# A change to a kernel

A Trainium2 kernel in raw Bass. Each change is traced through the code before it is run; then its result is given, and at the end why.

## The inputs

From the reference program:

~~~python
kernel_name = 'mk_rec_standalone_d1_rec_r8_82b683'
~~~

The reference program's inputs, by name, type and shape:

~~~text
r_x_num: float32 [512, 13]
r_x_cat: int32 [512, 26]
L0_rec_bias: float32 [1]
L0_rec_w_num: float32 [13, 1]
L0_rec_lin_cat: float32 [26, 12500, 1]
L0_rec_v_num: float32 [13, 64]
L0_rec_v_cat: float32 [26, 12500, 64]
L0_rec_W1: float32 [1677, 1024]
L0_rec_b1: float32 [1024]
L0_rec_W2: float32 [1024, 512]
L0_rec_b2: float32 [512]
L0_rec_W3: float32 [512, 256]
L0_rec_b3: float32 [256]
L0_rec_Wo: float32 [256, 1]
L0_rec_bo: float32 [1]
~~~

## The kernel

This version passes the check below. Parts that the changes do not touch are left out, as marked.

~~~python
from contextlib import ExitStack
from functools import partial
import concourse.bass as bass
from concourse import mybir
P = 128
F32 = mybir.dt.float32
F32R = mybir.dt.float32r
BF16 = mybir.dt.bfloat16
I32 = mybir.dt.int32
U8 = mybir.dt.uint8
ALU = mybir.AluOpType
ACT = mybir.ActivationFunctionType
AX = mybir.AxisListType
NUM = 13
FIELDS, VOCAB, K = 26, 12500, 64
ROW = K + 1
ROW_BYTES = 4 * ROW
BATCH = 512
TILES = BATCH // P
LAST = TILES - 1
H1, H2, H3 = 1024, 512, 256
CHUNKS = FIELDS * K // P
GROUPS = (CHUNKS + 1) // 2
HALF = 512
QUARTER = 256
STACK = 32
NV = K + 2
NW0, NV0, NX0 = 0, H1, H1 + NV
NSEL0 = NX0 + BATCH
NCOLS = NSEL0 + P
NROWS = 16
NPARTS = [slice(0, 544), slice(544, NX0), slice(NX0, NCOLS)]
W1_ITEMS, W2_ITEMS, W3_ITEMS = CHUNKS, (H1 // P) * H2 // H1, (H2 // P) * H3 // H1
ITEMS = W1_ITEMS + W2_ITEMS + W3_ITEMS
RING = 4
BIAS_SLOT = 2
SHARED = W1_ITEMS + 1
SLOTS = 3
LATE_CHUNK = CHUNKS - 2
LATE = [(2, 2 * LATE_CHUNK + 1), (2, 2 * LATE_CHUNK), (3, 2 * LATE_CHUNK + 1)]
LATE_TILES = [2, 3]
SP_SHARE = [P, 80, 96]
SP_ROWS = sum(SP_SHARE)
LATE_ROWS = [(i, p) for i, n in enumerate(SP_SHARE) for p in range(n)]
LATE_ROWS += [(i, p) for i, n in enumerate(SP_SHARE) for p in range(n, P)]
SLOW_ROWS = [3, 5]
ACT_HIGH = [(n // CHUNKS, n % CHUNKS) for n in range(CHUNKS + 4)]
ACT_HIGH += [(t, 0) for t in range(2, TILES)] + [(LAST, CHUNKS - 2), (LAST, CHUNKS - 1)]
DVE_HIGH = [(t, c) for t in range(TILES) for c in range(CHUNKS) if (t, c) not in ACT_HIGH]
LATE_FIELDS = [2 * LATE_CHUNK, 2 * LATE_CHUNK + 1]
def chunks_of(j):
    return 2 * j, min(2 * j + 2, CHUNKS)
def deepfm_kernel(nc, x_cat, late_cat, table, late_tables, numeric, row_consts, bias_rows, weights, out):
    with ExitStack() as ctx:
        def sb(name, shape, dt=F32):
            return ctx.enter_context(nc.sbuf_tensor(name, shape, dt))
        def ps(name, shape):
            return ctx.enter_context(nc.psum_tensor(name, shape, F32))
        def sem(name):
            return ctx.enter_context(nc.semaphore(name))
        cat = sb("cat", [P, TILES, FIELDS], I32)
        field_base = sb("field_base", [P, TILES, FIELDS], I32)
        rows = sb("rows", [P, TILES, FIELDS], I32)
        g = sb("g", [P, CHUNKS + len(LATE_TILES), 2 * ROW])
        late_cols = sb("late_cols", [1, len(LATE_ROWS)], I32)
        ident = sb("ident", [P, P])
        ident_r = sb("ident_r", [P, P], F32R)
        w_hi = sb("w_hi", [P, ITEMS, H1], F32R)
        w_lo = sb("w_lo", [P, ITEMS, H1], F32R)
        raw = sb("raw", [P, RING, H1])
        out_rows = raw[0:LAST, 0, 0:P]
        out_last = raw[0:1, 0, P:2 * P]
        biases = raw[:, BIAS_SLOT, 0:H2 + H3]
        biased3 = raw[:, (BIAS_SLOT + 1) % RING, 0:H3]
        num_r = sb("num_r", [P, NCOLS], F32R)
        consts = sb("consts", [P, H3 + 2])
        v_sq = sb("v_sq", [STACK, 1])
        x_hi = sb("x_hi", [P, SLOTS, P], F32R)
        x_lo = sb("x_lo", [P, SLOTS, P], F32R)
        h1t_hi = sb("h1t_hi", [P, H1 // P, P], F32R)
        h1t_lo = sb("h1t_lo", [P, H1 // P, P], F32R)
        h2t_hi = sb("h2t_hi", [P, H2 // P, P], F32R)
        h2t_lo = sb("h2t_lo", [P, H2 // P, P], F32R)
        junk_sq = sb("junk_sq", [P, 2 * P], BF16)
        junk_h3 = sb("junk_h3", [P, H3], BF16)
        junk_fm = junk_h3[:, 0:K]
        field_sum = sb("field_sum", [P, 2, GROUPS, ROW])
        sq_sum = sb("sq_sum", [P, 2, GROUPS])
        num_terms = sb("num_terms", [P, TILES, NV + 2])
        lin_const = sb("lin_const", [P, 1])
        num_sq_half = sb("num_sq_half", [P, TILES])
        s_vec = sb("s_vec", [P, ROW])
        s_all = sb("s_all", [P, ROW])
        fm_a = sb("fm_a", [P, 1])
        fm_b = sb("fm_b", [P, 1])
        fm_c = sb("fm_c", [P, 1])
        fm = sb("fm", [P, TILES])
        deep = sb("deep", [P, TILES])
        totals = sb("totals", [P, LAST])
        hidden = sb("hidden", [P, NCOLS])
        h1 = hidden[:, 0:H1]
        h2 = hidden[:, H1:H1 + H2]
        x_sq = hidden[0:STACK, NX0:NX0 + BATCH]
        sums_flat = field_sum[:, :, :, :].rearrange("p t j v -> p (t j v)")
        late_wrap = sums_flat[0:1, 0:len(LATE_ROWS)]
        wrap = sums_flat[:, GROUPS * ROW:GROUPS * ROW + TILES * FIELDS]
        acc1 = [ps(f"acc1_{i}", [P, HALF]) for i in range(2)]
        xt_ps = [ps(f"xt_ps{i}", [P, HALF]) for i in range(2)]
        ht_ps = [ps(f"ht_ps{i}", [P, HALF]) for i in range(2)]
        acc2 = ps("acc2", [P, HALF])
        acc3 = ps("acc3", [P, HALF])
        twin_ps = [ht_ps[0], ht_ps[1], acc2]
        act_twins = [ht_ps[1], acc2]
        quarter_ps = [ht_ps[0], ht_ps[1], xt_ps[1], acc1[0]]
        cat_in = [sem(f"cat_in{i}") for i in range(2)]
        late_cat_in = sem("late_cat_in")
        late_step = sem("late_step")
        late_ready = sem("late_ready")
        late_in = [sem(f"late_in{i}") for i in range(len(LATE))]
        late_pool_in = sem("late_pool_in")
        num_in = sem("num_in")
        consts_in = sem("consts_in")
        biases_in = sem("biases_in")
        raw_in = [sem(f"raw_in{i}") for i in range(RING)]
        rows_in = [sem(f"rows_in{c}") for c in range(CHUNKS)]
        base_made = sem("base_made")
        zeros_made = sem("zeros_made")
        num_zeroed = sem("num_zeroed")
        ident_made = sem("ident_made")
        ident_r_made = sem("ident_r_made")
        index_step = sem("index_step")
        rows_ready = sem("rows_ready")
        hi_made = sem("hi_made")
        twin_made = sem("twin_made")
        act_twin_made = sem("act_twin_made")
        lo_made = sem("lo_made")
        num_hi_made = sem("num_hi_made")
        num_lo_made = sem("num_lo_made")
        squares_made = sem("squares_made")
        num_ps = sem("num_ps")
        num_step = sem("num_step")
        xt_done = sem("xt_done")
        xhi_act = sem("xhi_act")
        xhi_dve = sem("xhi_dve")
        xlo_done = sem("xlo_done")
        l1_done = sem("l1_done")
        l1_half0 = sem("l1_half0")
        squared = sem("squared")
        summed = sem("summed")
        relu1a = sem("relu1a")
        relu1b = sem("relu1b")
        h1t_done = sem("h1t_done")
        h1hi_done = sem("h1hi_done")
# ... lines 154 to 161 left out
        fm_step = sem("fm_step")
        fm_done = sem("fm_done")
        acc3_free = sem("acc3_free")
        bias3_added = sem("bias3_added")
        deep_done = sem("deep_done")
        totals_made = sem("totals_made")
        row_turned = sem("row_turned")
        result_done = sem("result_done")
        stored = sem("stored")
        block = ctx.enter_context(nc.Block())
        def quarter(q):
            return slice(q * QUARTER, (q + 1) * QUARTER)
        def xt(n):
            return xt_ps[n % 2][:, 0:P]
        def xt_rows(n, count):
            return xt_ps[n % 2][0:count, P:2 * P]
        def is_late(t, c):
            return t in LATE_TILES and c == LATE_CHUNK
        def slot_of(t, c):
            return CHUNKS + LATE_TILES.index(t) if is_late(t, c) else c
        def slots_of(t, j):
            c0, c1 = chunks_of(j)
            return slice(c0, slot_of(t, c1 - 1) + 1, max(1, slot_of(t, c1 - 1) - c0))
        def embeddings(t, j):
            return g[:, slots_of(t, j), 1:1 + 2 * K]
        def linear(t, j):
            return g[:, slots_of(t, j), 0:2 * ROW:2 * ROW - 1]
        def x_high_made(eng, t, c):
            if (t, c) in ACT_HIGH:
                eng.wait_ge(xhi_act, ACT_HIGH.index((t, c)) + 1)
            else:
                eng.wait_ge(xhi_dve, DVE_HIGH.index((t, c)) + 1)
        def chunk_landed(eng, t, c):
            if is_late(t, c):
                for i, (tile, _) in enumerate(LATE):
                    if tile == t:
                        eng.wait_ge(late_in[i], 16 * P)
                if t == LAST:
                    eng.wait_ge(late_pool_in, 16)
            else:
                eng.wait_ge(rows_in[c], 32 * (t + 1))
        def late_numbers(eng, n0, count):
            numbers = [eng.alloc_register(f"late{n}") for n in range(n0, n0 + count)]
            eng.load(numbers, late_cols[0:1, n0:n0 + count])
            return numbers
        def late_row(eng, n, number):
            i, p = LATE_ROWS[n]
            tile, field = LATE[i]
            a = field % 2
            where = bass.ds(eng.snap(number, donate=True), ROW_BYTES)
            to = g[p:p + 1, CHUNKS + LATE_TILES.index(tile), a * ROW:(a + 1) * ROW]
            eng.dma_start(to.bitcast(U8), late_bytes[field][:, where]).then_inc(late_in[i], 16)
            eng.free_register(number)
        late_bytes = {f: late_tables[f].rearrange("v k -> (v k)").bitcast(U8).rearrange("(a b) -> a b", a=1)
                      for f in LATE_FIELDS}
        @block.sync
        def _(sp):
            by_tile = x_cat.rearrange("(t p) f -> p t f", p=P)
            sp.dma_start(cat[:, 0, :], x_cat[0:P, :]).then_inc(cat_in[0], 16)
            sp.dma_start(late_cols[:, :], late_cat).then_inc(late_cat_in, 16)
            sp.dma_start(raw[:, 0, :], weights[0]).then_inc(raw_in[0], 16)
            sp.dma_start(raw[:, 1, :], weights[1]).then_inc(raw_in[1], 16)
            sp.dma_start(raw[:, 2, :], weights[2]).then_inc(raw_in[2], 16)
            sp.dma_start(cat[:, 1:TILES, :], by_tile[:, 1:TILES, :]).then_inc(cat_in[1], 16)
            sp.dma_start(raw[:, 3, :], weights[3]).then_inc(raw_in[3], 16)
            sp.wait_ge(late_ready, 1)
            for n0 in range(0, SP_ROWS, STACK):
                for k, number in enumerate(late_numbers(sp, n0, min(STACK, SP_ROWS - n0))):
                    late_row(sp, n0 + k, number)
            by_rows = out.rearrange("(t b) o -> t (b o)", b=P)
            sp.wait_ge(result_done, 1)
            sp.dma_start(by_rows[0:LAST, :], out_rows).then_inc(stored, 16)
            sp.wait_ge(result_done, 2)
            sp.dma_start(by_rows[LAST:TILES, :], out_last).then_inc(stored, 16)
            sp.wait_ge(stored, 32)
        @block.gpsimd
        def _(pool):
            pool.iota(field_base[:, :, :], [[0, TILES], [VOCAB, FIELDS]], base=0,
                      channel_multiplier=0).then_inc(base_made, 1)
            pool.memset(ident[:, :], 0.0).then_inc(zeros_made, 1)
            pool.wait_ge(zeros_made, 1)
            pool.affine_select(out=ident[:, :], in_=ident[:, :], compare_op=ALU.not_equal, fill=1.0,
                               base=0, pattern=[[-1, P]], channel_multiplier=1).then_inc(ident_made, 1)
            for t in range(TILES):
                if t < 2:
                    pool.wait_ge(rows_ready, t + 1)
                for c in range(CHUNKS):
                    late = is_late(t, c)
                    if t > 0 and not late:
                        pool.wait_ge(xt_done, (t - 1) * CHUNKS + c + 1)
                        if c % 2 == 0:
                            pool.wait_ge(squared, (t - 1) * GROUPS + c // 2 + 1)
                            pool.wait_ge(summed, 2 * ((t - 1) * GROUPS + c // 2 + 1))
                    for a in range(2):
                        if late and (t, 2 * c + a) in LATE:
                            continue
                        pool.indirect_dma_start(
                            g[:, slot_of(t, c), a * ROW:(a + 1) * ROW], None, table,
                            bass.IndirectOffsetOnAxis(rows[:, t, 2 * c + a:2 * c + a + 1], 0))\
                            .then_inc(late_pool_in if late else rows_in[c], 16)
        @block.scalar
        def _(act):
            def weight(i):
                act.wait_ge(lo_made, 2 * (i - RING + 1))
                act.dma_start(raw[:, i % RING, :], weights[i]).then_inc(raw_in[i % RING], 16)
            def numeric_stacks(k0, k1):
                for k in range(k0, k1):
                    n = NSEL0 if k == 1 else NCOLS
                    act.dma_start(hidden[k * STACK:k * STACK + NROWS, 0:n], numeric[:, 0:n])\
                      .then_inc(num_in, 16)
            def high_part(i):
                act.wait_ge(raw_in[i % RING], 16 * (i // RING + 1))
                act.activation(w_hi[:, i, :], raw[:, i % RING, :], ACT.Copy).then_inc(hi_made, 1)
                if i >= SHARED:
                    act.wait_ge(lo_made, 2 * i - 2)
                    act.activation(act_twins[i % 2][:, :].bitcast(F32R), raw[:, i % RING, HALF:H1], ACT.Copy)\
                       .then_inc(act_twin_made, 1)
            def x_high(t, c):
                n = t * CHUNKS + c
                if n >= SLOTS:
                    act.wait_ge(l1_done, n - SLOTS + 1)
                act.wait_ge(xt_done, n + 1)
                act.activation(x_hi[:, n % SLOTS, :], xt(n), ACT.Copy).then_inc(xhi_act, 1)
            def squares(t, j):
                c0, c1 = chunks_of(j)
                for c in range(c0, c1):
                    chunk_landed(act, t, c)
                if j == 0 and t >= 2:
                    act.wait_ge(fm_done, t - 1)
                if t * GROUPS + j > 0:
                    act.wait_ge(squared, t * GROUPS + j)
                act.activation(junk_sq[:, 0:(c1 - c0) * P], embeddings(t, j), ACT.Square,
                               accum_out=sq_sum[:, t % 2, j:j + 1]).then_inc(squared, 1)
            def numeric_high(part):
                act.wait_ge(num_in, 48)
                act.activation(num_r[:, NPARTS[part]], hidden[:, NPARTS[part]], ACT.Copy)\
                   .then_inc(num_hi_made, 1)
            def numeric_squares():
                act.activation(junk_h3[0:STACK, 0:K], hidden[0:STACK, NV0:NV0 + K], ACT.Square,
                               accum_out=v_sq[:, :]).then_inc(squares_made, 1)
                act.wait_ge(num_hi_made, len(NPARTS))
                act.activation(x_sq, x_sq, ACT.Square).then_inc(squares_made, 1)
            def hidden1_relu(t):
                act.wait_ge(l1_half0, t + 1)
                act.activation(h1[:, 0:HALF], acc1[0][:, :], ACT.Relu).then_inc(relu1a, 1)
            def hidden1_high(t, a):
                act.wait_ge(h1t_done, 2 * t + a + 1)
                act.activation(h1t_hi[:, 4 * a:4 * a + 4, :], ht_ps[a][:, :], ACT.Copy)\
                   .then_inc(h1hi_done, 1)
            def hidden2_high(t):
                act.wait_ge(h2t_done, t + 1)
                act.activation(h2t_hi[:, :, :], ht_ps[0][:, :], ACT.Relu).then_inc(h2hi_done, 1)
            act.wait_ge(ident_made, 1)
            act.activation(ident_r[:, :], ident[:, :], ACT.Copy).then_inc(ident_r_made, 1)
            high_part(0)
            high_part(1)
            for c in range(CHUNKS):
                x_high(0, c)
                weight(c + RING)
                if c + 2 <= W1_ITEMS + 1:
                    high_part(c + 2)
                if c == 4:
                    act.wait_ge(num_zeroed, 1)
                    numeric_stacks(0, 1)
                if c == 5:
                    numeric_stacks(1, 3)
                if c == 6:
                    act.dma_start(consts[:, :], row_consts).then_inc(consts_in, 16)
                if c % 2 or c == CHUNKS - 1:
                    squares(0, c // 2)
                if 7 <= c <= 9:
                    numeric_high(c - 7)
                if c == 10:
                    numeric_squares()
            def numbers_by_act(n0, count):
                return iter(enumerate(late_numbers(act, n0, count), n0))
            def rows_by_act(numbers, count):
                for _ in range(count):
                    n, number = next(numbers)
                    late_row(act, n, number)
            hidden1_relu(0)
            x_high(1, 0)
            weight(17)
            high_part(15)
            x_high(1, 1)
            squares(1, 0)
            high_part(16)
            x_high(1, 2)
            high_part(17)
            x_high(1, 3)
            act.wait_ge(lo_made, 2 * (ITEMS - RING + BIAS_SLOT - ITEMS % RING + 1))
            act.dma_start(biases, bias_rows).then_inc(biases_in, 16)
            squares(1, 1)
            hidden1_high(0, 0)
            hidden1_high(0, 1)
            numbers = numbers_by_act(SP_ROWS, 24)
            squares(1, 2)
            rows_by_act(numbers, 4)
            squares(1, 3)
            hidden2_high(0)
            rows_by_act(numbers, 6)
            squares(1, 4)
            rows_by_act(numbers, 7)
            squares(1, 5)
            rows_by_act(numbers, 7)
            squares(1, 6)
            hidden1_relu(1)
            x_high(2, 0)
            hidden1_high(1, 0)
            hidden1_high(1, 1)
            numbers = numbers_by_act(SP_ROWS + 24, 24)
            squares(2, 0)
            rows_by_act(numbers, 4)
            hidden2_high(1)
            rows_by_act(numbers, 8)
            squares(2, 1)
            rows_by_act(numbers, 8)
            squares(2, 2)
            rows_by_act(numbers, 4)
            squares(2, 3)
            numbers = numbers_by_act(SP_ROWS + 48, 32)
            rows_by_act(numbers, 4)
            squares(2, 4)
            rows_by_act(numbers, 5)
            squares(2, 5)
            rows_by_act(numbers, 5)
            squares(2, 6)
            hidden1_relu(2)
            x_high(3, 0)
            hidden1_high(2, 0)
            hidden1_high(2, 1)
            rows_by_act(numbers, 3)
            squares(3, 0)
            hidden2_high(2)
            rows_by_act(numbers, 5)
            squares(3, 1)
            rows_by_act(numbers, 5)
            squares(3, 2)
            rows_by_act(numbers, 5)
            squares(3, 3)
            squares(3, 4)
            x_high(3, 11)
            squares(3, 5)
            x_high(3, 12)
            squares(3, 6)
            act.wait_ge(l1_half0, TILES)
            for q in range(2):
                act.activation(h1[:, quarter(q)], acc1[0][:, quarter(q)], ACT.Relu).then_inc(relu1a, 1)
            for q in range(4):
                act.wait_ge(h1t_done, 2 * LAST + q + 1)
                act.activation(h1t_hi[:, 2 * q:2 * q + 2, :], quarter_ps[q][:, 0:QUARTER], ACT.Copy)\
                   .then_inc(h1hi_done, 1)
            act.wait_ge(l2_done, TILES)
            act.activation(hidden[:, H1:H1 + QUARTER], acc2[:, 0:QUARTER], ACT.Relu).then_inc(relu2, 1)
            for a in range(2):
                act.wait_ge(h2t_done, TILES + a)
                act.activation(h2t_hi[:, 2 * a:2 * a + 2, :], ht_ps[a][:, 0:2 * P], ACT.Copy)\
                   .then_inc(h2hi_done, 1)
        @block.vector
        def _(dve):
            flat = cat[:, :, :].rearrange("p t f -> p (t f)")
            all_rows = rows[:, :, :].rearrange("p t f -> p (t f)")
            base = field_base[:, :, :].rearrange("p t f -> p (t f)")
            def row_numbers(cols, step):
                dve.tensor_scalar(wrap[:, cols], flat[:, cols], 0.0, float(VOCAB), ALU.is_lt, ALU.mult)\
                   .then_inc(index_step, 1)
                dve.wait_ge(index_step, step + 1)
                dve.scalar_tensor_tensor(wrap[:, cols], flat[:, cols], -float(VOCAB), wrap[:, cols],
                                         ALU.max, ALU.add).then_inc(index_step, 1)
                dve.wait_ge(index_step, step + 2)
                dve.wait_ge(base_made, 1)
                dve.scalar_tensor_tensor(all_rows[:, cols], wrap[:, cols], float(VOCAB - 1), base[:, cols],
                                         ALU.min, ALU.add).then_inc(rows_ready, 1)
            def late_row_numbers():
                dve.wait_ge(late_cat_in, 16)
                dve.tensor_scalar(late_wrap, late_cols[:, :], 0.0, float(VOCAB), ALU.is_lt, ALU.mult)\
                   .then_inc(late_step, 1)
                dve.wait_ge(late_step, 1)
                dve.scalar_tensor_tensor(late_wrap, late_cols[:, :], -float(VOCAB), late_wrap,
                                         ALU.max, ALU.add).then_inc(late_step, 1)
                dve.wait_ge(late_step, 2)
                dve.tensor_scalar(late_cols[:, :], late_wrap, float(VOCAB - 1), float(ROW_BYTES),
                                  ALU.min, ALU.mult).then_inc(late_ready, 1)
            def low_part(d):
                i, cols = d // 2, slice(d % 2 * HALF, (d % 2 + 1) * HALF)
# ... lines 447 to 449 left out
                elif d % 2 == 0:
                    dve.wait_ge(twin_made, 2 * SHARED + i - SHARED + 1)
                    twin = ht_ps[0]
                else:
                    dve.wait_ge(act_twin_made, i - SHARED + 1)
                    twin = act_twins[i % 2]
                dve.tensor_tensor(w_lo[:, i, cols], raw[:, i % RING, cols], twin[:, :],
                                  ALU.subtract).then_inc(lo_made, 1)
            def numeric_low(part, rows_, cols):
                dve.wait_ge(num_hi_made, part + 1)
                tile = num_r[rows_, cols]
                dve.tensor_tensor(tile, hidden[rows_, cols], tile.bitcast(F32), ALU.subtract)\
                   .then_inc(num_lo_made, 1)
            def numeric_terms():
                dve.wait_ge(num_ps, TILES)
                terms = acc3[:, 0:TILES * (NV + 2)].rearrange("p (t v) -> p t v", t=TILES)
                dve.tensor_copy(num_terms[:, :, 0:NV + 1], terms[:, :, 0:NV + 1])\
                   .then_inc(acc3_free, 1)
                dve.wait_ge(consts_in, 16)
                dve.tensor_tensor(lin_const[:, :], consts[:, H3:H3 + 1], consts[:, H3 + 1:H3 + 2],
                                  ALU.add).then_inc(num_step, 1)
                dve.wait_ge(acc3_free, 1)
                dve.wait_ge(num_step, 1)
                dve.tensor_scalar(num_sq_half[:, :], num_terms[:, :, NV], -0.5, lin_const[:, :],
                                  ALU.mult, ALU.add).then_inc(num_step, 1)
                dve.wait_ge(num_step, 2)
                dve.tensor_tensor(num_terms[:, :, K], num_terms[:, :, K], num_sq_half[:, :],
                                  ALU.add).then_inc(num_step, 1)
            def x_low(t, c):
                n = t * CHUNKS + c
                if (t, c) in DVE_HIGH:
                    dve.wait_ge(l1_done, n - SLOTS + 1)
                    dve.wait_ge(xt_done, n + 1)
                    dve.tensor_copy(x_hi[:, n % SLOTS, :], xt(n)).then_inc(xhi_dve, 1)
                x_high_made(dve, t, c)
                dve.tensor_tensor(x_lo[:, n % SLOTS, :], xt(n), x_hi[:, n % SLOTS, :].bitcast(F32),
                                  ALU.subtract).then_inc(xlo_done, 1)
            def sums(t, j):
                for c in range(*chunks_of(j)):
                    chunk_landed(dve, t, c)
                dve.tensor_reduce(field_sum[:, t % 2, j, 0:K],
                                  embeddings(t, j).rearrange("p c (a k) -> p k c a", a=2),
                                  AX.XY, ALU.add).then_inc(summed, 1)
                dve.tensor_reduce(field_sum[:, t % 2, j, K:ROW], linear(t, j), AX.XY, ALU.add)\
                   .then_inc(summed, 1)
            def hidden1_relu(t):
                dve.wait_ge(l1_done, (t + 1) * CHUNKS)
                dve.tensor_scalar(h1[:, HALF:H1], acc1[1][:, :], 0.0, None, ALU.max).then_inc(relu1b, 1)
            def hidden1_low(t, a):
                dve.wait_ge(h1hi_done, 2 * t + a + 1)
                dve.tensor_tensor(h1t_lo[:, 4 * a:4 * a + 4, :],
                                  ht_ps[a][:, :].rearrange("p (c b) -> p c b", b=P),
                                  h1t_hi[:, 4 * a:4 * a + 4, :].bitcast(F32), ALU.subtract)\
                   .then_inc(h1lo_done, 1)
            def hidden2_bias(t):
                dve.wait_ge(l2_done, t + 1)
                dve.wait_ge(biases_in, 16)
                dve.tensor_tensor(h2, acc2[:, :], biases[:, 0:H2], ALU.add).then_inc(relu2, 1)
            def hidden2_low(t):
                dve.wait_ge(h2hi_done, t + 1)
                dve.scalar_tensor_tensor(h2t_lo[:, :, :], ht_ps[0][:, :].rearrange("p (c b) -> p c b", b=P),
                                         0.0, h2t_hi[:, :, :].bitcast(F32), ALU.max, ALU.subtract)\
                   .then_inc(h2lo_done, 1)
            def field_sums(t):
                dve.wait_ge(summed, 2 * (t + 1) * GROUPS)
                dve.tensor_reduce(s_vec[:, :], field_sum[:, t % 2, :, :].rearrange("p j k -> p k j"), AX.X,
                                  ALU.add).then_inc(fm_step, 1)
            def all_sums(t):
                dve.wait_ge(fm_step, 5 * t + 1)
                dve.tensor_tensor(s_all[:, :], s_vec[:, :], num_terms[:, t, 0:ROW], ALU.add)\
                   .then_inc(fm_step, 1)
                dve.wait_ge(squared, (t + 1) * GROUPS)
                dve.tensor_reduce(fm_b[:, :], sq_sum[:, t % 2, :], AX.X, ALU.add).then_inc(fm_step, 1)
            def interactions(t):
                dve.wait_ge(fm_step, 5 * t + 3)
                dve.tensor_tensor_reduce(junk_fm, s_all[:, 0:K], s_all[:, 0:K], 0.5, 0.0,
                                         ALU.mult, ALU.add, fm_a[:, :]).then_inc(fm_step, 1)
                dve.scalar_tensor_tensor(fm_c[:, :], fm_b[:, :], -0.5, s_all[:, K:ROW],
                                         ALU.mult, ALU.add).then_inc(fm_step, 1)
                dve.wait_ge(fm_step, 5 * t + 5)
                dve.tensor_tensor(fm[:, t:t + 1], fm_c[:, :], fm_a[:, :], ALU.add).then_inc(fm_done, 1)
            def deep_sum(t):
                dve.wait_ge(l3_done, t + 1)
                h3 = acc3[:, 0:H3]
                if t < LAST:
                    dve.tensor_tensor(biased3, h3, biases[:, H2:H2 + H3], ALU.add).then_inc(bias3_added, 1)
                    dve.wait_ge(bias3_added, t + 1)
                    h3 = biased3
                dve.scalar_tensor_tensor(junk_h3[:, :], h3, 0.0, consts[:, 0:H3],
                                         ALU.max, ALU.mult, accum_out=deep[:, t:t + 1])\
                   .then_inc(deep_done, 1)
            def first_totals():
                dve.wait_ge(fm_done, LAST)
                dve.wait_ge(deep_done, LAST)
                dve.tensor_tensor(totals[:, :], fm[:, 0:LAST], deep[:, 0:LAST], ALU.add)\
                   .then_inc(totals_made, 1)
            def first_rows(n):
                dve.wait_ge(row_turned, 1)
                dve.tensor_copy(out_rows, xt_rows(n, LAST)).then_inc(result_done, 1)
            def last_row(n):
                dve.wait_ge(row_turned, 2)
                dve.tensor_copy(out_last, xt_rows(n, 1)).then_inc(result_done, 1)
            dve.wait_ge(cat_in[0], 16)
            row_numbers(slice(0, FIELDS), 0)
            late_row_numbers()
            dve.memset(hidden[:, :], 0.0).then_inc(num_zeroed, 1)
            low_part(0)
            low_part(1)
            for c in range(CHUNKS):
                x_low(0, c)
                if c == 2:
                    dve.wait_ge(cat_in[1], 16)
                    row_numbers(slice(FIELDS, TILES * FIELDS), 2)
                low_part(2 * c + 2)
                low_part(2 * c + 3)
# ... lines 565 to 665 left out
        def _(pe):
            halves = [(acc1[a], slice(a * HALF, (a + 1) * HALF)) for a in range(2)]
            pick = num_r[:, NSEL0:NCOLS]
            def twin(i):
                pe.wait_ge(hi_made, i + 1)
                if i >= SHARED:
                    pe.wait_ge(lo_made, 2 * i if i == SHARED else 2 * i - 1)
                    pe.matmul(ht_ps[0][:, :], ident_r[:, :], w_hi[:, i, 0:HALF], start=True, stop=True)\
                        .then_inc(twin_made, 1)
                    return
                for a in range(2):
                    d = 2 * i + a
# ... lines 678 to 681 left out
            def turn_rows(t, c):
                n = t * CHUNKS + c
                if n >= 2:
                    pe.wait_ge(xlo_done, n - 1)
                chunk_landed(pe, t, c)
                pe.transpose(xt(n), g[:, slot_of(t, c), 1:1 + P], ident[:, :]).then_inc(xt_done, 1)
            def first_step(t, turn=None):
                n = t * CHUNKS
                x_high_made(pe, t, 0)
                for a, relu in enumerate((relu1a, relu1b)):
                    acc, w = halves[a]
                    pe.wait_ge(relu, t)
# ... lines 694 to 703 left out
            def layer1_a(t, c):
                n = t * CHUNKS + c
                x_high_made(pe, t, c)
                for acc, w in halves:
                    pe.matmul(acc[:, :], x_hi[:, n % SLOTS, :], w_hi[:, c, w], start=(c == 0), stop=False)
            def layer1_b(t, c):
                n = t * CHUNKS + c
                if t == 0:
                    pe.wait_ge(lo_made, 2 * (c + 1))
                for acc, w in halves:
                    pe.matmul(acc[:, :], x_hi[:, n % SLOTS, :], w_lo[:, c, w], start=False, stop=False)
                pe.wait_ge(xlo_done, n + 1)
                for acc, w in halves:
                    mm = pe.matmul(acc[:, :], x_lo[:, n % SLOTS, :], w_hi[:, c, w], start=False, stop=False)
                mm.then_inc(l1_done, 1)
            def layer1_last(t):
# ... lines 720 to 723 left out
                x_high_made(pe, t, c)
                for a, (acc, w) in enumerate(halves):
                    pe.matmul(acc[:, :], x_hi[:, n % SLOTS, :], w_hi[:, c, w], start=False, stop=False)
                    pe.matmul(acc[:, :], x_hi[:, n % SLOTS, :], w_lo[:, c, w], start=False, stop=False)
                    if a == 0:
                        pe.wait_ge(xlo_done, n + 1)
                    pe.matmul(acc[:, :], x_lo[:, n % SLOTS, :], w_hi[:, c, w], start=False, stop=True)\
                        .then_inc(l1_half0 if a == 0 else l1_done, 1)
            def layer1_numeric(t):
                for acc, w in halves:
                    pe.matmul(acc[:, :], num_r[:, NX0 + t * P:NX0 + (t + 1) * P], num_r[:, w],
                              start=False, stop=False)
            def step(t, c):
                layer1_a(t, c)
                turn_rows(t, c + 1)
                layer1_b(t, c)
            def numeric_terms(t):
                at = t * (NV + 2)
                pe.matmul(acc3[:, at:at + NV], num_r[:, NX0 + t * P:NX0 + (t + 1) * P],
                          num_r[:, NV0:NV0 + NV], start=True, stop=True)
                pe.matmul(acc3[:, at + NV:at + NV + 1], x_sq[:, t * P:(t + 1) * P], v_sq[:, :],
                          start=True, stop=True).then_inc(num_ps, 1)
            def turn_hidden1(t, a):
                pe.wait_ge((relu1a, relu1b)[a], t + 1)
                if t == 0:
                    pe.wait_ge(lo_made, 2 * ITEMS)
                elif a == 0:
                    pe.wait_ge(h2lo_done, t)
                else:
                    pe.wait_ge(h1lo_done, 2 * t)
                for c in range(4):
                    mm = pe.transpose(ht_ps[a][:, c * P:(c + 1) * P],
                                      h1[:, a * HALF + c * P:a * HALF + (c + 1) * P], ident[:, :])
                mm.then_inc(h1t_done, 1)
            def layer2(t, half):
                chunks = [(c, W1_ITEMS + c // 2, slice(c % 2 * H2, (c % 2 + 1) * H2))
                          for c in range(4 * half, 4 * half + 4)]
                if half == 0 and t > 0:
                    pe.wait_ge(relu2, t)
                pe.wait_ge(h1hi_done, 2 * t + half + 1)
# ... lines 764 to 772 left out
            def turn_hidden2(t):
                pe.wait_ge(relu2, t + 1)
                pe.wait_ge(h1lo_done, 2 * t + 1)
                for c in range(4):
                    mm = pe.transpose(ht_ps[0][:, c * P:(c + 1) * P], h2[:, c * P:(c + 1) * P],
                                      ident[:, :])
                mm.then_inc(h2t_done, 1)
            i3 = W1_ITEMS + W2_ITEMS
            def layer3_high(chunks, first=False):
                for c in chunks:
                    w = slice(c * H3, (c + 1) * H3)
                    pe.matmul(acc3[:, 0:H3], h2t_hi[:, c, :], w_hi[:, i3, w], start=(first and c == 0),
                              stop=False)
                    pe.matmul(acc3[:, 0:H3], h2t_hi[:, c, :], w_lo[:, i3, w], start=False, stop=False)
            def layer3_low(chunks, last):
                for c in chunks:
                    mm = pe.matmul(acc3[:, 0:H3], h2t_lo[:, c, :], w_hi[:, i3, c * H3:(c + 1) * H3],
                                   start=False, stop=(last and c == H2 // P - 1))
                return mm
            def layer3(t):
                if t == 0:
                    pe.wait_ge(acc3_free, 1)
                else:
                    pe.wait_ge(deep_done, t)
                pe.wait_ge(h2hi_done, t + 1)
                layer3_high(range(4), True)
                pe.wait_ge(h2lo_done, t + 1)
                layer3_low(range(4), True).then_inc(l3_done, 1)
            def first_rows(n):
                pe.wait_ge(totals_made, 1)
                pe.matmul(xt_rows(n, LAST), totals[:, :], ident[:, :], start=True, stop=True)\
                    .then_inc(row_turned, 1)
            def last_row(n):
                pe.wait_ge(fm_done, TILES)
                pe.matmul(xt_rows(n, 1), fm[:, LAST:TILES], ident[:, :], start=True, stop=False)
                pe.wait_ge(deep_done, TILES)
                pe.matmul(xt_rows(n, 1), deep[:, LAST:TILES], ident[:, :], start=False, stop=True)\
                    .then_inc(row_turned, 1)
# ... lines 811 to 813 left out
            for c in range(CHUNKS - 1):
                twin(c + 1)
                if c + 1 in SLOW_ROWS:
                    layer1_a(0, c)
                    layer1_b(0, c)
                    turn_rows(0, c + 1)
                else:
                    step(0, c)
                if c == CHUNKS - 2:
# ... lines 823 to 856 left out
            for t in range(2, TILES):
# ... lines 858 to 871 left out
                if t == LAST:
# ... lines 873 to 877 left out
                    pe.wait_ge(result_done, 1)
                else:
                    step(t, 7)
                for c in range(8, CHUNKS - 1):
# ... lines 882 to 891 left out
            def part2(c, at):
                i, w0 = W1_ITEMS + c // 2, c % 2 * H2 + at
                return i, slice(w0, w0 + QUARTER)
            def part2_high(chunks, acc, at):
                for c in chunks:
                    i, w = part2(c, at)
                    pe.matmul(acc, h1t_hi[:, c, :], w_hi[:, i, w], start=False, stop=False)
                    pe.matmul(acc, h1t_hi[:, c, :], w_lo[:, i, w], start=False, stop=False)
            def part2_low(chunks, acc, at):
                for c in chunks:
                    i, w = part2(c, at)
                    mm = pe.matmul(acc, h1t_lo[:, c, :], w_hi[:, i, w], start=False,
                                   stop=(c == H1 // P - 1))
                return mm
            def turn_quarter(q):
                for c in range(2):
                    mm = pe.transpose(quarter_ps[q][:, c * P:(c + 1) * P],
                                      h1[:, (2 * q + c) * P:(2 * q + c + 1) * P], ident[:, :])
                mm.then_inc(h1t_done, 1)
# ... lines 911 to 953 left out
def kernel(r_x_num, r_x_cat, L0_rec_bias, L0_rec_w_num, L0_rec_lin_cat, L0_rec_v_num, L0_rec_v_cat,
# ... lines 955 to 961 left out
    v_cat, lin_cat = np.asarray(L0_rec_v_cat), np.asarray(L0_rec_lin_cat)
    table = np.empty((FIELDS, VOCAB, ROW), f32)
    table[0::2, :, 1:], table[0::2, :, :1] = v_cat[0::2], lin_cat[0::2]
    table[1::2, :, :K], table[1::2, :, K:] = v_cat[1::2], lin_cat[1::2]
    table = table.reshape(FIELDS * VOCAB, ROW)
    numeric = np.zeros((NROWS, NCOLS), f32)
    numeric[:NUM, :H1] = W1[:NUM]
# ... lines 969 to 982 left out
    weights = np.concatenate([
        W1[NUM:].reshape(W1_ITEMS, P, H1),
        W2.reshape(W2_ITEMS, 2, P, H2).transpose(0, 2, 1, 3).reshape(W2_ITEMS, P, H1),
        W3.reshape(W3_ITEMS, 4, P, H3).transpose(0, 2, 1, 3).reshape(W3_ITEMS, P, H1)])
    late_at = np.array([(LATE[i][0] * P + p, LATE[i][1]) for i, p in LATE_ROWS])
    late_cat = np.ascontiguousarray(x_cat[late_at[:, 0], late_at[:, 1]]).reshape(1, len(LATE_ROWS))
    by_field = table.reshape(FIELDS, VOCAB, ROW)
    arrays = {"x_cat": x_cat, "late_cat": late_cat, "table": table, "numeric": numeric, "row_consts": row_consts,
              "bias_rows": bias_rows, "weights": weights, **{f"late_table{f}": by_field[f] for f in LATE_FIELDS}}
    nc = bacc.Bacc("TRN2", target_bir_lowering=False, num_devices=1)
    args = {name: nc.dram_tensor(f"in_{name}", a.shape, mybir.dt.from_np(a.dtype), kind="ExternalInput").ap()
            for name, a in arrays.items()}
    out = nc.dram_tensor("out", (BATCH, 1), F32, kind="ExternalOutput").ap()
# ... lines 996 to 998 left out
    r = run_bass_kernel_spmd(nc, [{f"in_{name}": a for name, a in arrays.items()}], core_ids=[0])
    return r.results[0]["out"]
~~~

## The check

Each version is built for the chip and then run in the instruction-level simulator with its race detector on. The run must end, and the outputs must be finite and agree with the reference within bounds. A version can fail by a data race, a semaphore race, a deadlock, NaN or inf, wrong values, a read of memory that it has not written, or a refusal by the build. The simulator fills memory that was never written with NaN and refuses most reads of bytes that still belong to an earlier tile. The race detector takes semaphore waits and drains, with what follows from them, as order. Queue order serves between TensorE's matmuls and transposes, except in the row-tile case below; on another engine it does not order a compute instruction's write after an earlier compute instruction's read, whatever the distance. It also counts as data races, when nothing orders them, two engines on one PSUM bank and 32-partition quadrant, reads included; two matmuls from different row tiles of one tiling mode into one bank and quadrant; and two Pool instructions in which different Q7 cores both read or both write the same 16 partitions, the cores being counted from each operand's start partition. A wait on an engine's compute instruction covers its earlier compute instructions. Most reads of SBUF or PSUM bytes last written under another tensor's name are refused, padding included.

## Change 1, to the kernel above

~~~diff
--- before.py
+++ after.py
@@ -37,9 +37,9 @@
 SHARED = W1_ITEMS + 1
 SLOTS = 3
 LATE_CHUNK = CHUNKS - 2
-LATE = [(2, 2 * LATE_CHUNK + 1), (2, 2 * LATE_CHUNK), (3, 2 * LATE_CHUNK + 1)]
+LATE = [(2, 2 * LATE_CHUNK + 1), (2, 2 * LATE_CHUNK), (3, 2 * LATE_CHUNK + 1), (3, 2 * LATE_CHUNK)]
 LATE_TILES = [2, 3]
-SP_SHARE = [P, 80, 96]
+SP_SHARE = [P, 100, 86, 0]
 SP_ROWS = sum(SP_SHARE)
 LATE_ROWS = [(i, p) for i, n in enumerate(SP_SHARE) for p in range(n)]
 LATE_ROWS += [(i, p) for i, n in enumerate(SP_SHARE) for p in range(n, P)]
@@ -47,6 +47,8 @@
 ACT_HIGH = [(n // CHUNKS, n % CHUNKS) for n in range(CHUNKS + 4)]
 ACT_HIGH += [(t, 0) for t in range(2, TILES)] + [(LAST, CHUNKS - 2), (LAST, CHUNKS - 1)]
 DVE_HIGH = [(t, c) for t in range(TILES) for c in range(CHUNKS) if (t, c) not in ACT_HIGH]
+FIRST_ROWS = [2, 1, 4, 1, 4, 2, 2, 2, 1, 1, 1, 1, 2]
+ACT_ROWS = len(LATE) * P - SP_ROWS
 LATE_FIELDS = [2 * LATE_CHUNK, 2 * LATE_CHUNK + 1]
 def chunks_of(j):
     return 2 * j, min(2 * j + 2, CHUNKS)
@@ -60,7 +62,7 @@
             return ctx.enter_context(nc.semaphore(name))
         cat = sb("cat", [P, TILES, FIELDS], I32)
         field_base = sb("field_base", [P, TILES, FIELDS], I32)
-        rows = sb("rows", [P, TILES, FIELDS], I32)
+        rows = field_base
         g = sb("g", [P, CHUNKS + len(LATE_TILES), 2 * ROW])
         late_cols = sb("late_cols", [1, len(LATE_ROWS)], I32)
         ident = sb("ident", [P, P])
@@ -117,7 +119,6 @@
         late_step = sem("late_step")
         late_ready = sem("late_ready")
         late_in = [sem(f"late_in{i}") for i in range(len(LATE))]
-        late_pool_in = sem("late_pool_in")
         num_in = sem("num_in")
         consts_in = sem("consts_in")
         biases_in = sem("biases_in")
@@ -196,8 +197,6 @@
                 for i, (tile, _) in enumerate(LATE):
                     if tile == t:
                         eng.wait_ge(late_in[i], 16 * P)
-                if t == LAST:
-                    eng.wait_ge(late_pool_in, 16)
             else:
                 eng.wait_ge(rows_in[c], 32 * (t + 1))
         def late_numbers(eng, n0, count):
@@ -246,19 +245,18 @@
                 if t < 2:
                     pool.wait_ge(rows_ready, t + 1)
                 for c in range(CHUNKS):
-                    late = is_late(t, c)
-                    if t > 0 and not late:
+                    if is_late(t, c):
+                        continue
+                    if t > 0:
                         pool.wait_ge(xt_done, (t - 1) * CHUNKS + c + 1)
                         if c % 2 == 0:
                             pool.wait_ge(squared, (t - 1) * GROUPS + c // 2 + 1)
                             pool.wait_ge(summed, 2 * ((t - 1) * GROUPS + c // 2 + 1))
                     for a in range(2):
-                        if late and (t, 2 * c + a) in LATE:
-                            continue
                         pool.indirect_dma_start(
                             g[:, slot_of(t, c), a * ROW:(a + 1) * ROW], None, table,
                             bass.IndirectOffsetOnAxis(rows[:, t, 2 * c + a:2 * c + a + 1], 0))\
-                            .then_inc(late_pool_in if late else rows_in[c], 16)
+                            .then_inc(rows_in[c], 16)
         @block.scalar
         def _(act):
             def weight(i):
@@ -311,15 +309,24 @@
             def hidden2_high(t):
                 act.wait_ge(h2t_done, t + 1)
                 act.activation(h2t_hi[:, :, :], ht_ps[0][:, :], ACT.Relu).then_inc(h2hi_done, 1)
+            def numbers_by_act(n0, count):
+                return iter(enumerate(late_numbers(act, SP_ROWS + n0, count), SP_ROWS + n0))
+            def rows_by_act(numbers, count):
+                for _ in range(count):
+                    n, number = next(numbers)
+                    late_row(act, n, number)
             act.wait_ge(ident_made, 1)
             act.activation(ident_r[:, :], ident[:, :], ACT.Copy).then_inc(ident_r_made, 1)
             high_part(0)
             high_part(1)
+            act.wait_ge(late_ready, 1)
+            first = numbers_by_act(0, 32)
             for c in range(CHUNKS):
                 x_high(0, c)
                 weight(c + RING)
                 if c + 2 <= W1_ITEMS + 1:
                     high_part(c + 2)
+                rows_by_act(first, FIRST_ROWS[c])
                 if c == 4:
                     act.wait_ge(num_zeroed, 1)
                     numeric_stacks(0, 1)
@@ -333,12 +340,6 @@
                     numeric_high(c - 7)
                 if c == 10:
                     numeric_squares()
-            def numbers_by_act(n0, count):
-                return iter(enumerate(late_numbers(act, n0, count), n0))
-            def rows_by_act(numbers, count):
-                for _ in range(count):
-                    n, number = next(numbers)
-                    late_row(act, n, number)
             hidden1_relu(0)
             x_high(1, 0)
             weight(17)
@@ -351,59 +352,40 @@
             x_high(1, 3)
             act.wait_ge(lo_made, 2 * (ITEMS - RING + BIAS_SLOT - ITEMS % RING + 1))
             act.dma_start(biases, bias_rows).then_inc(biases_in, 16)
-            squares(1, 1)
+            rows_by_act(first, 8)
             hidden1_high(0, 0)
             hidden1_high(0, 1)
-            numbers = numbers_by_act(SP_ROWS, 24)
-            squares(1, 2)
-            rows_by_act(numbers, 4)
-            squares(1, 3)
+            numbers = numbers_by_act(32, 32)
+            rows_by_act(numbers, 24)
             hidden2_high(0)
-            rows_by_act(numbers, 6)
-            squares(1, 4)
-            rows_by_act(numbers, 7)
-            squares(1, 5)
-            rows_by_act(numbers, 7)
-            squares(1, 6)
+            rows_by_act(numbers, 8)
+            numbers = numbers_by_act(64, 32)
+            rows_by_act(numbers, 14)
             hidden1_relu(1)
             x_high(2, 0)
             hidden1_high(1, 0)
+            rows_by_act(numbers, 1)
             hidden1_high(1, 1)
-            numbers = numbers_by_act(SP_ROWS + 24, 24)
-            squares(2, 0)
+            rows_by_act(numbers, 17)
+            numbers = numbers_by_act(96, 32)
+            rows_by_act(numbers, 1)
+            hidden2_high(1)
+            rows_by_act(numbers, 31)
+            numbers = numbers_by_act(128, 32)
             rows_by_act(numbers, 4)
-            hidden2_high(1)
-            rows_by_act(numbers, 8)
-            squares(2, 1)
-            rows_by_act(numbers, 8)
-            squares(2, 2)
-            rows_by_act(numbers, 4)
-            squares(2, 3)
-            numbers = numbers_by_act(SP_ROWS + 48, 32)
-            rows_by_act(numbers, 4)
-            squares(2, 4)
-            rows_by_act(numbers, 5)
-            squares(2, 5)
-            rows_by_act(numbers, 5)
-            squares(2, 6)
             hidden1_relu(2)
             x_high(3, 0)
             hidden1_high(2, 0)
+            rows_by_act(numbers, 1)
             hidden1_high(2, 1)
-            rows_by_act(numbers, 3)
-            squares(3, 0)
+            rows_by_act(numbers, 27)
             hidden2_high(2)
-            rows_by_act(numbers, 5)
-            squares(3, 1)
-            rows_by_act(numbers, 5)
-            squares(3, 2)
-            rows_by_act(numbers, 5)
-            squares(3, 3)
-            squares(3, 4)
+            numbers = numbers_by_act(160, 19)
+            rows_by_act(numbers, 19)
+            numbers = numbers_by_act(179, ACT_ROWS - 179)
+            rows_by_act(numbers, ACT_ROWS - 179)
             x_high(3, 11)
-            squares(3, 5)
             x_high(3, 12)
-            squares(3, 6)
             act.wait_ge(l1_half0, TILES)
             for q in range(2):
                 act.activation(h1[:, quarter(q)], acc1[0][:, quarter(q)], ACT.Relu).then_inc(relu1a, 1)
@@ -492,6 +474,14 @@
                                   AX.XY, ALU.add).then_inc(summed, 1)
                 dve.tensor_reduce(field_sum[:, t % 2, j, K:ROW], linear(t, j), AX.XY, ALU.add)\
                    .then_inc(summed, 1)
+                if t * GROUPS + j > GROUPS:
+                    if j == 0:
+                        dve.wait_ge(fm_done, t - 1)
+                    dve.wait_ge(squared, t * GROUPS + j)
+                    rows_ = embeddings(t, j)
+                    dve.scalar_tensor_tensor(junk_sq[:, 0:rows_.shape[1] * P].rearrange("p (c k) -> p c k", k=P),
+                                             rows_, 1.0, rows_, ALU.mult, ALU.mult,
+                                             accum_out=sq_sum[:, t % 2, j:j + 1]).then_inc(squared, 1)
             def hidden1_relu(t):
                 dve.wait_ge(l1_done, (t + 1) * CHUNKS)
                 dve.tensor_scalar(h1[:, HALF:H1], acc1[1][:, :], 0.0, None, ALU.max).then_inc(relu1b, 1)
~~~

### Trace

1. Hunks in order, no judgement.
 - `LATE` gains `(3, 2 * LATE_CHUNK)`. `SP_SHARE` becomes `[P, 100, 86, 0]`. `LATE_ROWS`, `late_cols`, `late_in` and `late_wrap` follow.
 - `FIRST_ROWS` and `ACT_ROWS` are new counts for the ACT queue.
 - `rows = field_base` makes the row numbers share the base's buffer.
 - `late_pool_in` goes, from its declaration and from `chunk_landed`.
 - The Pool loop skips late chunks altogether.
 - On ACT, `numbers_by_act` and `rows_by_act` move up, a `late_ready` wait is added, and late-row DMAs are spread over the first tile.
 - The rest of the ACT stream loses `squares` from (1,1) on and gets new row counts.
 - `sums` on DVE gains those squares, writing `junk_sq` and `sq_sum` and incrementing `squared`.

2. Counts. SP rows: 128 + 100 + 86 + 0 = 314. The second part of `LATE_ROWS` is 0 + 28 + 42 + 128 = 198, so `len(LATE_ROWS)` is 512 and `ACT_ROWS` is 198. Before, it was 384. `FIRST_ROWS` sums to 24, and with `rows_by_act(first, 8)` the first batch of 32 is used up. Later batches: 24+8; 14+1+17; 1+31; 4+1+27; 19; 198-179 = 19. Their starts are 32, 64, 96, 128, 160, 179, so every number is issued once and each batch of registers is freed before the next is allocated. The counts are consistent.

3. Does each `late_in[i]` reach `16 * P`? Every i has exactly 128 rows between SP and ACT, each adding 16, giving 2048. Tile 3 now waits `late_in[2]` and `late_in[3]`, and both halves of slot 14 come from these. The removed `late_pool_in` wait covered a Pool gather that no longer exists. Closed by `eng.wait_ge(late_in[i], 16 * P)`.

4. Can ACT hang on `act.wait_ge(late_ready, 1)`? DVE reaches `late_ready` after `cat_in[0]`, `base_made` and `late_cat_in`. Those come from SP DMAs without waits and from Pool's first instruction. No ACT product is needed, so this wait ends.

5. Is `rows = field_base` safe? The last `scalar_tensor_tensor` of `row_numbers` reads `base[:, cols]` and writes `all_rows[:, cols]`: same elements, same order, same dtype. `dve.wait_ge(base_made, 1)` orders the iota before it, and the two calls use disjoint columns, 0..25 and 26..103. Pool's gathers wait `rows_ready`. No fault.

6. What did the longer `late_wrap` touch? `late_wrap = sums_flat[0:1, 0:len(LATE_ROWS)]` now covers partition 0, elements 0..511. `wrap` starts at `GROUPS * ROW` = 7 * 65 = 455 and runs to 558. With 384 the two were disjoint; now elements 455..511 of partition 0 belong to both. The whole `field_sum` row is 2 * 455 = 910 elements, so neither slice goes out of bounds.

7. First trip through the shared bytes. `row_numbers(slice(0, FIELDS), 0)` uses elements 455..480. Its third instruction reads `wrap[:, cols]` and ends with `.then_inc(rows_ready, 1)`. Next on DVE is `late_row_numbers`: `dve.wait_ge(late_cat_in, 16)`, then `dve.tensor_scalar(late_wrap, ...)`, which writes elements 0..511 of partition 0, including 455..480.
 What orders that write after the read? DVE never waits on `rows_ready` here. The `index_step` waits stand before the reader, and cover only its predecessors. `late_cat_in` is incremented by an SP DMA that SP issues without any wait, so it carries nothing about the reader. The check says queue order on an engine other than TensorE does not order a compute instruction's write after an earlier compute instruction's read. The Trainium skill's VectorE page likewise says its drain is a start-to-start gap rather than a data-visibility fence. An unordered write after read follows, on partition 0, bytes 1820..1923 of `field_sum`.

8. The opposite overlap: at c == 2, `row_numbers(slice(FIELDS, ...), 2)` writes elements 481..558, of which 481..511 were read by the third late instruction, which increments `late_ready`. ACT waited on `late_ready` before `x_high(0, 0)`, and DVE has passed `xhi_act` through `x_high_made` in `x_low(0, 0)`. That chain orders this pair; only the pair of step 7 is open.

9. Squares on DVE. The condition `t * GROUPS + j > GROUPS` starts at (1,1), index 8, while ACT's last is (1,0), index 7. DVE waits `squared` >= 8 first, which covers ACT's writes of `junk_sq`; each later trip waits the previous increment. At (3,6), index 27, it waits for 27 and makes 28. `rows_` is `[P, 2, 128]`, or `[P, 1, 128]` for j = 6, and `junk_sq` is cut to match. Both inputs are SBUF tensors starting at the same partition, so the quadrant rule is met.

10. Reuse of `sq_sum[:, t % 2, :]`: at j = 0 the wait `fm_done >= t - 1` covers tile t-2's reader. Whether DVE's program places `interactions(t - 2)` before `sums(t, 0)` stands in the omitted lines 565 to 665; this is not guessed at.

11. Space: `late_cols` grows by 512 bytes and the separate `rows` gives back 416, so 96 bytes net. The printed tensors total:
 - `cat` and `field_base` 832, `g` 7800, `late_cols` 2048, identities 1024: 11704.
 - `w_hi` and `w_lo` 147456, `raw` 16384, `num_r` 6920, `consts` 1032, `v_sq` 4: 183500.
 - `x_*` 3072, `h1t_*` 8192, `h2t_*` 4096, junk 1024: 199884.
 - `field_sum` 3640, `sq_sum` 56, `num_terms` 1088, the small ones 596, `hidden` 6920: 212184.
 The Trainium skill's SBUF page gives about 208 KiB usable, leaving about 600 bytes. Padding each tensor to 32 bytes would add under 400. It fits.

12. Weighing. The pair in step 7 is present on every schedule, because no semaphore connects reader and writer, and it comes within DVE's first instructions. Values would probably still be right, since the writer trails the reader, but the race detector does not accept queue order there. The omitted DVE order is only a possible later matter. The forecast is a data race on `field_sum`, between the read of `wrap` in `row_numbers` and the write of `late_wrap` in `late_row_numbers`.

Verdict before the run: it fails with a data race (chance of passing: 5 in 100).

### Result

The version failed with a data race.

~~~text
RaceCondition: Single-core race (core 0)
WRITE(field_sum) without proper synchronization with prior op READ(field_sum) which is DVE instruction #3, but this WRITE is only synchronized with DVE instructions through #2.
Prior Instruction I-1215 : DVE TensorScalarPtr wait:S[base_made]>=1 out=[dt.int32@field_base_set:[[104, 128], [1, 26]]] in=[dt.float32@field_sum_set+455:[[910, 128], [1, 26]], 12499, dt.int32@field_base_set:[[104, 128], [1, 26]]] op0=AluOpType.min reverse0=False op1=AluOpType.add reverse1=False apply_transpose=False is_tensor_scalar_addr=False is_scalar_tensor_tensor=True is_tensor_tensor_scan=False negate_second_output=False  update:S[rows_ready]++1
Current Instruction I-1217 : DVE TensorScalarPtr wait:S[late_cat_in]>=16 out=[dt.float32@field_sum_set:[[910, 1], [1, 512]]] in=[dt.int32@late_cols_set:[[512, 1], [1, 512]], 0, 12500] op0=AluOpType.is_lt reverse0=False op1=AluOpType.mult reverse1=False apply_transpose=False is_tensor_scalar_addr=False is_scalar_tensor_tensor=False is_tensor_tensor_scan=False negate_second_output=False  update:S[late_step]++1
~~~

## Trying a fix

Step 7 found this fault: I-1215, DVE instruction #3, reads `field_sum` from element 455, and I-1217 writes elements 0..511 of partition 0, ordered only through #2. Moving `wrap` past `late_wrap` removes that overlap and the one in step 8, which a wait would leave.

~~~diff
--- before.py
+++ after.py
@@ -106,5 +106,5 @@
         sums_flat = field_sum[:, :, :, :].rearrange("p t j v -> p (t j v)")
         late_wrap = sums_flat[0:1, 0:len(LATE_ROWS)]
-        wrap = sums_flat[:, GROUPS * ROW:GROUPS * ROW + TILES * FIELDS]
+        wrap = sums_flat[:, len(LATE_ROWS):len(LATE_ROWS) + TILES * FIELDS]
         acc1 = [ps(f"acc1_{i}", [P, HALF]) for i in range(2)]
         xt_ps = [ps(f"xt_ps{i}", [P, HALF]) for i in range(2)]
~~~

`late_wrap` keeps elements 0..511 and `wrap` takes 512..615 of 910, so the two are disjoint and no space is added. `wrap` now also reaches the sums of group 2 of tile 1, but `sums` waits for gathers that stand behind the second `rows_ready`. The remaining risk is a fault that the early stop hid, likely in the moved squares or in the DVE order of the omitted lines. A pass is more probable than not. Chance of passing: 77 in 100.

The patched version passed the check.

The run confirms that with `wrap` on elements 512..615 and `late_wrap` on 0..511 the check passes, so neither the moved squares nor DVE's order in the omitted lines, where the forecast placed a likely hidden fault, fails it. The patched version was not run on a chip. The patch cures the fault by removing the shared bytes; it adds no wait and gives up no part of the change. By the check's rules, `dve.wait_ge(rows_ready, 1)` before the first write of `late_wrap` would also have ordered the reported pair; that was not run.

## Why change 1 failed

The deciding rule is the check's: outside TensorE, queue order does not order a compute instruction's write after an earlier compute instruction's read, at any distance. In the kernel before the change `late_wrap` ended at element 383, below the start of `wrap` at 455, so the same two instructions shared no bytes.

Chip harm is unclear. The Trainium skill calls VectorE's queue strict FIFO and measures stale data for a read after a write, which does not settle a write after a read. The writer also starts far below element 455.

The trace in hindsight. Steps 6 and 7 decided the case and hold: the first found the overlap, the second that no wait orders the write.

Step 8's opposite pair was closed through `late_ready` and `xhi_act`. The first run stopped earlier and did not test it, and the patched version no longer has the shared bytes. Step 10 left DVE's order in the omitted lines open. The pass of the patched version found no fault there, in the moved squares, in `rows = field_base` or in the space that step 11 adds up.

To carry over. When a change lengthens a list that sizes a slice of a shared scratch buffer, recompute the end of that slice against the start of every other slice of the buffer. Where they now overlap, look for what orders each later write after the earlier reads of the shared bytes. Between compute instructions outside TensorE, the place in the queue does not. A wait on the reader's increment or on that of a later compute instruction of its engine does, and so does a chain of waits that leads back to either, as in step 8, or a drain.
